# Gated cross-attention block with a shared and routed expert feed-forward

A Trainium2 kernel in raw Bass, and a series of changes to it. Each change is traced through the code, then its result is given.

For each context the kernel normalises context and latent rows, projects queries, keys and values, and runs sixteen heads in `PAIRS` = 8 pairs, splitting many operands into a high and a low part so that three matmuls stand for one. PE, ScalarE, VectorE and Pool each run their own `batch` loop, in which work for the next one or two contexts is interleaved with the current one. A second phase normalises the result, scores a router, and runs one shared and `E` routed experts over `G` token groups, accumulating in `accT` before the final transposes and the gated residual. Eight PSUM banks and a few SBUF slots are reused throughout. Only counting semaphores order the engines, and Pool raises fifteen of them by a starting offset such as `A0` or `C0` before its own per-context work begins.

## The inputs

The reference program's inputs, by name, type and shape:

~~~text
x: float32 [16, 112, 256]
ctx_1024: float32 [16, 375, 256]
g_xattn: float32 [1]
g_ffn: float32 [1]
L0_xattn_Wq: float32 [256, 1024]
L0_xattn_Wkv: float32 [256, 2048]
L0_xattn_Wo: float32 [1024, 256]
L0_xattn_ln1_w: float32 [256]
L0_xattn_ln1_b: float32 [256]
L0_xattn_ln2_w: float32 [256]
L0_xattn_ln2_b: float32 [256]
L0_ffn_gate_w: float32 [4, 256]
L0_ffn_eg: float32 [4, 688, 256]
L0_ffn_eu: float32 [4, 688, 256]
L0_ffn_ed: float32 [4, 256, 688]
L0_ffn_sg: float32 [688, 256]
L0_ffn_su: float32 [688, 256]
L0_ffn_sd: float32 [256, 688]
~~~

## The kernel

This version passes the check below. Parts that the changes do not touch are left out, as marked.

~~~python
from contextlib import ExitStack
import concourse.bass as bass
from concourse import mybir
ALU = mybir.AluOpType
ACT = mybir.ActivationFunctionType
AX = mybir.AxisListType
F32 = mybir.dt.float32
F32R = mybir.dt.float32r
EPS = 1e-5
P = 128
DH = 64
KT = 4
CT = 3
PAIRS = 8
GB = 4
def flamingo_block(nc, x, ctx_in, g_xattn, g_ffn, Wq, Wkv, Wo, ln_wb,
                   gate_wT, gateT, upT, downT, out):
    B, L, D = x.shape
    S = ctx_in.shape[1]
    INNER = Wq.shape[1]
    E1, _, I = gateT.shape
    E = E1 - 1
    C = D // P
    SK = S + L
    KW = (SK + KT - 1) // KT * KT
    KR = KW // KT
    SR = S // CT
    H = INNER // DH
    assert H == 2 * PAIRS and S % CT == 0 and KW - SK == 1 and C == 2
    N = B * L
    GT = GB * L
    G = B // GB
    MS = [116] * 4 + [112] * 2
    MO = [sum(MS[:m]) for m in range(6)]
    M6 = len(MS)
    assert sum(MS) == I
    GUW = 2 * C * I
    FW = GUW + M6 * D
    SPLIT = lambda t: t.bitcast(F32)
    with ExitStack() as life:
        def sem(name):
            return life.enter_context(nc.semaphore(name))
        def sb(stack, name, shape, dt=F32):
            return stack.enter_context(nc.sbuf_tensor(name, shape, dt))
# ... lines 45 to 115 left out
        comb_dram = nc.dram_tensor("comb_dram", (E * B, L), F32, kind="Internal").ap()
        bank = [life.enter_context(nc.psum_tensor(f"bank{i}", [P, 512], F32)) for i in range(8)]
# ... lines 118 to 163 left out
        ROUTED = 12
        def plain(eng):
            eng.sem_inc(waited, 1)
        block = life.enter_context(nc.Block())
        @block.sync
        def _(sp):
            def load_ctx(t):
                if not isinstance(t, int):
                    sp.wait_ge(lat_done, t)
                elif t > 0:
                    sp.wait_ge(lat_done, t)
                sp.dma_start(ctx_raw[:, :, :],
                             ctx_in[bass.ds(t, 1), :, :].rearrange("a (c p) d -> p (a c) d", p=SR)
                             ).then_inc(ctx_loaded, 16)
# ... lines 178 to 197 left out
            def load_expert(k):
                gate = gateT[k, :, :].rearrange("(c p) i -> p c i", p=P)
                up = upT[k, :, :].rearrange("(c p) i -> p c i", p=P)
                for n, w in enumerate((gate, up)):
                    sp.dma_start(raw[:, n * C * I:(n + 1) * C * I].rearrange("p (c i) -> p c i", c=C),
                                 w).then_inc(ffw_in, 16)
                for m0, m1 in ((0, 4), (4, M6)):
                    sp.dma_start(
                        raw[0:MS[m0], GUW + m0 * D:GUW + m1 * D].rearrange("p (m d) -> p m d", d=D),
                        downT[k, MO[m0]:MO[m0] + (m1 - m0) * MS[m0], :].rearrange(
                            "(m p) d -> p m d", p=MS[m0])).then_inc(ffw_in, 16)
            def load_comb(k):
                sp.dma_start(cb[k % 2][:, :],
                             comb_dram[(k - 1) * B:k * B, :].rearrange("b l -> (b l)")
                             .partition_broadcast(P)).then_inc(cb_in[k % 2], 16)
            sp.wait_ge(wv_lo, C)
            sp.wait_ge(wo_lo, 1)
            load_expert(0)
            sp.wait_ge(x1_done, X0 + B)
            sp.dma_start(gw[:, :, :], gate_wT.rearrange("(c p) e -> p c e", p=P)
                         ).then_inc(gw_in, 16)
# ... lines 219 to 231 left out
            QB = B // 4
# ... lines 233 to 238 left out
        def _(pe):
            def three(out_ap, w_hi, w_lo, m_hi, m_lo, start, stop):
                pe.matmul(out_ap, w_hi, m_hi, start=start, stop=False)
                pe.matmul(out_ap, w_hi, m_lo, start=False, stop=False)
                return pe.matmul(out_ap, w_lo, m_hi, start=False, stop=stop)
            def turn_rows(t, c, bank_free):
                pe.wait_ge(rows_done, t + 1)
                for s, at_least in bank_free:
                    pe.wait_ge(s, at_least)
                for r in range(CT + 1):
                    n = SR if r < CT else L
                    mm = pe.transpose(bM[:, r * SR:r * SR + n], rows[0:n, r, c * P:(c + 1) * P],
                                      ident[0:n, 0:n])
                mm.then_inc(kvt_done, 1)
            def project_q(t, half, bank_free):
                pe.wait_ge(xq_done, t + 1)
                for s, at_least in bank_free:
                    pe.wait_ge(s, at_least)
                for i in range(4):
                    j = 4 * half + i
                    for c in range(C):
                        mm = pe.matmul(bM[:, i * L:(i + 1) * L], wq[:, c, j * P:(j + 1) * P],
                                       xq[:, c, :], start=(c == 0), stop=(c == C - 1))
                mm.then_inc(qproj, 1)
            def project_k(t, j):
                if j == 0:
                    pe.wait_ge(kv_lo_done, t + 1)
                    if not (isinstance(t, int) and t == 0):
                        pe.wait_ge(v_out, PAIRS * t)
                else:
                    pe.wait_ge(k_lo_done, PAIRS * t + j)
                for c in range(C):
                    mm = three(bK[:, 0:KW], wkv_h[:, c, j * P:(j + 1) * P],
                               wkv_l[:, c, j * P:(j + 1) * P], kv_h[:, c, :], kv_l[:, c, :],
                               c == 0, c == C - 1)
                mm.then_inc(kproj, 1)
            def project_v(t, i, half):
                last = (i, half) == (PAIRS // 2 - 1, 1)
                to = bK if last else bV
                if last:
                    pe.wait_ge(k_lo_done, PAIRS * (t + 1))
# ... lines 280 to 290 left out
            def scores(b, j):
                pe.wait_ge(k_lo_done, PAIRS * b + j + 1)
                pe.wait_ge(q_lo_done, 2 * b + j // 4 + 1)
                for u in range(2):
                    pe.wait_ge(exped, H * b + 2 * j + u)
                    half = slice(DH * u, DH * (u + 1))
                    three(bS[u][0:L, 0:KW], q_h[half, j, :], q_l[half, j, :],
                          k_h[half, j, :], k_l[half, j, :], True, True).then_inc(scored, 1)
            def turn(b, j):
                for u in range(2):
                    n = H * b + 2 * j + u
                    pe.wait_ge(normed, n + 1)
                    pe.wait_ge(turned_out, n + 1)
                    for s in range(KT):
                        mm = pe.transpose(bT[u][0:KR, s * L:(s + 1) * L],
                                          prob[:, (2 * j + u) % 4, s * KR:(s + 1) * KR],
                                          ident[0:L, 0:L])
                    mm.then_inc(turned, 1)
            def weigh(b, j):
                pe.wait_ge(turned_out, C0 + H * b + 2 * j + 2)
                if j % 2 == 0:
                    pe.wait_ge(v_out, PAIRS * b + j + 2)
                if j % 4 == 0:
                    pe.wait_ge(o_lo_done, O0 + 2 * b + j // 4)
                for s in range(KT):
                    for u in range(2):
                        mm = pe.matmul(bO[DH * u:DH * (u + 1), (j % 4) * L:(j % 4 + 1) * L],
                                       v[:, s, P * j + DH * u:P * j + DH * (u + 1)],
                                       probT[:, (2 * j + u) % 4, s, :],
                                       start=(s == 0), stop=(s == KT - 1))
                mm.then_inc(pv_done, 1)
            def project_out(b, bank_free):
                pe.wait_ge(o_lo_done, O0 + 2 * b + 2)
                for s, at_least in bank_free:
                    pe.wait_ge(s, at_least)
                for j in range(PAIRS):
                    mm = three(bM[0:L, 0:D], o_h[:, j, :], o_l[:, j, :], wo_h[:, j, :],
                               wo_l[:, j, :], j == 0, j == PAIRS - 1)
                mm.then_inc(wo_done, 1)
            def batch(b, next1, next2):
                for j in range(PAIRS):
                    if j > 0:
                        scores(b, j)
                        turn(b, j - 1)
                    if next1:
                        project_k(b + 1, j)
                        if j >= 2:
                            project_v(b + 1, (j - 2) // 2, j % 2)
                    if j > 0:
                        weigh(b, j - 1)
                    if next1 and j == 4:
                        project_q(b + 1, 0, [(x1_done, X0 + b)])
                    if next2 and j == 5:
                        turn_rows(b + 2, 0, [(q_lo_done, 2 * b + 3)])
                    if next2 and j == 6:
                        turn_rows(b + 2, 1, [(val_done, 2 * b + 5)])
                if next1:
                    project_q(b + 1, 1, [(val_done, 2 * b + 6)] if next2
                              else [(q_lo_done, 2 * b + 3)])
                turn(b, PAIRS - 1)
                if next1:
                    project_v(b + 1, 3, 0)
                    project_v(b + 1, 3, 1)
                weigh(b, PAIRS - 1)
                if next1:
                    scores(b + 1, 0)
                project_out(b, [(q_lo_done, 2 * b + 4)] if next1 else [(x1_done, X0 + b)])
            pe.wait_ge(const_set, 4)
            turn_rows(0, 0, [])
            turn_rows(0, 1, [(val_done, 1)])
            pe.wait_ge(wq_in, 16)
            project_q(0, 0, [(val_done, 2)])
            pe.wait_ge(wk_lo, C)
            for j in range(PAIRS):
                project_k(0, j)
                if j == 0:
                    project_q(0, 1, [(q_lo_done, 1)])
                if j == 1:
                    scores(0, 0)
                if j == 2:
                    turn_rows(1, 0, [(q_lo_done, 2)])
                if j == 3:
                    turn_rows(1, 1, [(val_done, 3)])
            pe.wait_ge(wv_lo, C)
            for i in range(PAIRS // 2):
                project_v(0, i, 0)
                project_v(0, i, 1)
            pe.wait_ge(wo_lo, 1)
            with pe.Fori(0, B - 2) as b:
                batch(b, True, True)
            batch(B - 2, True, False)
            batch(B - 1, False, False)
            def turn_ffn(b, u):
                pe.wait_ge(xrow_done, b + 1)
                pe.wait_ge(xn_lo_done, b + 1)
                for c in range(C):
                    mm = pe.transpose(bT[u][:, c * L:(c + 1) * L], xrow[u][:, c * P:(c + 1) * P],
                                      ident[0:L, 0:L])
                mm.then_inc(xt_done, 1)
            def gate_scores(b, u):
                pe.wait_ge(xn_copied, b + 1)
                for c in range(C):
                    mm = pe.matmul(bM[0:L, bass.ds(b * E, E)], xnT[u][:, c, :], gw[:, c, :],
                                   start=(c == 0), stop=(c == C - 1))
                mm.then_inc(gated, 1)
            pe.wait_ge(gw_in, 16)
            with pe.Fori(0, B // 2) as i:
# ... lines 398 to 401 left out
            def hidden(k, wt, g, m):
                n = (k * G + g) * M6 + m
                pe.wait_ge(h_mul, n + 1)
                for part, to, done in ((0, gb, gate_mm), (1, ub, up_mm)):
                    for c in range(C):
                        cols = slice((C * part + c) * I + MO[m], (C * part + c) * I + MO[m] + MS[m])
                        tok = bass.ds(g * GT, GT)
                        mm = three(to[m % 2][0:MS[m], 0:GT], w_h[wt][:, cols], w_l[wt][:, cols],
                                   xn_h[:, c, tok], xn_l[:, c, tok], c == 0, c == C - 1)
                    mm.then_inc(done, 1)
            def down(k, wt, g, m):
                n = (k * G + g) * M6 + m
                pe.wait_ge(h_lo_done, H0 + n + 1)
                if m == 0:
                    pe.wait_ge(y_out, Y0 + C * (k * G + g))
                for c in range(C):
                    cols = slice(GUW + m * D + c * P, GUW + m * D + (c + 1) * P)
                    mm = three(yb[c][:, 0:GT], w_h[wt][0:MS[m], cols], w_l[wt][0:MS[m], cols],
                               h_h[0:MS[m], m, :], h_l[0:MS[m], m, :], m == 0, m == M6 - 1)
                mm.then_inc(down_mm, 1)
            def expert(k, wt):
                pe.wait_ge(ffw_lo, k + 1)
                plain(pe)
                with pe.Fori(0, G) as g:
                    hidden(k, wt, g, 0)
                    hidden(k, wt, g, 1)
                    for m in range(2, M6):
                        if m < M6 - 1:
                            down(k, wt, g, m - 2)
                        hidden(k, wt, g, m)
                    for m in range(M6 - 3, M6):
                        down(k, wt, g, m)
            pe.wait_ge(xn_lo_done, R0 + B)
            expert(0, 0)
            pe.wait_ge(route, ROUTED)
            pe.transpose(bM[0:E * B, 0:L], comb[:, :, :].rearrange("l e b -> l (e b)"),
                         ident[0:L, 0:L]).then_inc(comb_t, 1)
            with pe.Fori(0, E // 2) as i:
                expert(2 * i + 1, 1)
                expert(2 * i + 2, 0)
            pe.wait_ge(acc_done, A0 + C * G * E)
            for b in range(B):
                u = b % 2
                if b >= 2:
                    pe.wait_ge(fin, b - 1)
                for c in range(C):
                    mm = pe.transpose(bT[u][0:L, c * P:(c + 1) * P],
                                      accT[:, c, b * L:(b + 1) * L], ident[:, :])
                mm.then_inc(yt_done, 1)
        @block.scalar
        def _(act):
            def split_w(dst, src, loaded, at_least, done):
                act.wait_ge(loaded, at_least)
                act.activation(dst, src, ACT.Copy).then_inc(done, 1)
            def values_in(t, c):
                act.wait_ge(kvt_done, 2 * t + c + 1)
                if not (isinstance(t, int) and t == 0):
                    act.wait_ge(kv_hi_done, t)
                    act.wait_ge(kv_lo_done, t)
                    act.wait_ge(xq_done, t)
                act.activation(val[:, c, 0:S], bM[:, 0:S], ACT.Identity,
                               bias=lnw[:, 1, c:c + 1], scale=lnw[:, 0, c:c + 1])
                act.activation(val[:, c, S:SK], bM[:, S:SK], ACT.Identity,
                               bias=lnw[:, 3, c:c + 1], scale=lnw[:, 2, c:c + 1]
                               ).then_inc(val_done, 1)
            def keys_hi(t, j):
                act.wait_ge(kproj, PAIRS * t + j + 1)
                act.activation(k_h[:, j, :], bK[:, 0:KW], ACT.Copy).then_inc(k_hi_done, 1)
            def values_out(t, i, half):
                act.wait_ge(vproj, PAIRS * t + 2 * i + half + 1)
                if not (isinstance(t, int) and t == 0):
                    act.wait_ge(pv_done, V0 + PAIRS * (t - 1) + 2 * i + 2)
                src = bK if (i, half) == (PAIRS // 2 - 1, 1) else bV
                act.activation(v[:, 2 * half:2 * half + 2, 2 * P * i:2 * P * (i + 1)],
                               src[0:KR, :].rearrange("p (s n) -> p s n", s=2), ACT.Copy
                               ).then_inc(v_out, 1)
            def queries_hi(t, half):
                act.wait_ge(qproj, 2 * t + half + 1)
                act.activation(q_h[:, 4 * half:4 * half + 4, :],
                               bM[:, 0:4 * L].rearrange("p (j l) -> p j l", j=4), ACT.Copy,
                               scale=DH ** -0.5).then_inc(q_hi_done, 1)
            def exps(b, j):
                for u in range(2):
                    h = 2 * j + u
                    act.wait_ge(maxed, H * b + h + 1)
                    act.wait_ge(turned, H * b + h)
                    act.activation(prob[:, h % 4, 0:SK], bS[u][0:L, 0:SK], ACT.Exp,
                                   bias=nmax[:, h:h + 1], accum_out=rsum[:, h:h + 1]
                                   ).then_inc(exped, 1)
            def heads_hi(b, half):
                act.wait_ge(pv_done, V0 + PAIRS * b + 4 * half + 4)
                act.wait_ge(wo_done, W0 + b)
                act.activation(o_h[:, 4 * half:4 * half + 4, :],
                               bO[:, 0:4 * L].rearrange("p (j l) -> p j l", j=4), ACT.Copy
                               ).then_inc(o_hi_done, 1)
            def batch(b, next1, next2):
                for j in range(PAIRS):
                    if j > 0:
                        exps(b, j)
                    if next1:
                        keys_hi(b + 1, j)
                        if j >= 2:
                            values_out(b + 1, (j - 2) // 2, j % 2)
                        if j == 4:
                            queries_hi(b + 1, 0)
                    if j == 4:
                        heads_hi(b, 0)
                    if next2 and j >= 5 and j < 7:
                        values_in(b + 2, j - 5)
                if next1:
                    queries_hi(b + 1, 1)
                heads_hi(b, 1)
                if next1:
                    values_out(b + 1, 3, 0)
                    values_out(b + 1, 3, 1)
                    exps(b + 1, 0)
            act.wait_ge(small_in, 48)
            act.wait_ge(const_set, 4)
            act.activation(tgate[:, :], gates[:, :], ACT.Tanh).then_inc(tanh_done, 1)
            for c in range(C):
                split_w(wkv_h[:, c, 0:INNER], raw[:, c * INNER:(c + 1) * INNER],
                        wk_in, 16 * C, wk_hi)
            values_in(0, 0)
            values_in(0, 1)
# ... lines 526 to 539 left out
            split_w(wo_h[:, :, :], raw[:, 0:PAIRS * D].rearrange("p (j d) -> p j d", j=PAIRS),
                    wo_in, 16, wo_hi)
            for i in range(PAIRS // 2):
                values_out(0, i, 0)
                values_out(0, i, 1)
            with act.Fori(0, B - 2) as b:
                batch(b, True, True)
            batch(B - 2, True, False)
            batch(B - 1, False, False)
            act.wait_ge(x1_done, X0 + B)
            act.wait_ge(ffw_in, 64)
            act.activation(w_h[0][:, 0:GUW], raw[:, 0:GUW], ACT.Copy)
            act.activation(w_h[0][0:MS[0], GUW:GUW + 4 * D], raw[0:MS[0], GUW:GUW + 4 * D],
                           ACT.Copy)
            act.activation(w_h[0][0:MS[4], GUW + 4 * D:FW], raw[0:MS[4], GUW + 4 * D:FW],
                           ACT.Copy).then_inc(ffw_hi, 1)
            with act.Fori(0, B // 2) as i:
                for u in range(2):
                    b = 2 * i + u
                    act.wait_ge(xt_done, R0 + b + 1)
                    src = bT[u][:, 0:C * L].rearrange("p (c l) -> p c l", c=C)
                    act.activation(xn_h[:, :, bass.ds(b * L, L)], src, ACT.Copy
                                   ).then_inc(xn_hi_done, 1)
                    act.wait_ge(gated, G0 + b)
                    act.activation(xnT[u][:, :, :], src, ACT.Copy).then_inc(xn_copied, 1)
            act.wait_ge(route, 2)
            act.activation(ex[:, :, :], lg[:, :, :], ACT.Exp).then_inc(route_exp, 1)
            def expert(k, wt, shared, more):
                with act.Fori(0, G) as g:
                    for m in range(M6):
                        n = (k * G + g) * M6 + m
                        act.wait_ge(gate_mm, n + 1)
                        act.wait_ge(h_mul, n + 1)
                        act.activation(sl[0:MS[m], m % 2, :], gb[m % 2][0:MS[m], 0:GT], ACT.Silu
                                       ).then_inc(silu_done, 1)
                        if more and m in (2, 3):
                            if m == 2:
                                act.wait_ge(ffw_in, 64 * (k + 2))
                                act.wait_ge(down_mm, D0 + M6 * G * k)
                                act.activation(w_h[1 - wt][:, bass.ds(g * I, I)],
                                               raw[:, bass.ds(g * I, I)], ACT.Copy)
                            else:
                                cols = bass.ds(g * D + GUW, D)
                                act.activation(w_h[1 - wt][0:MS[0], cols], raw[0:MS[0], cols],
                                               ACT.Copy).then_inc(ffw_piece, 1)
                    if shared:
                        act.wait_ge(down_mm, D0 + (k * G + g + 1) * M6)
                        for c in range(C):
                            act.activation(accT[:, c, bass.ds(g * GT, GT)], yb[c][:, 0:GT],
                                           ACT.Copy).then_inc(y_out, 1)
                if more:
                    act.activation(w_h[1 - wt][0:MS[4], GUW + 4 * D:FW],
                                   raw[0:MS[4], GUW + 4 * D:FW], ACT.Copy).then_inc(ffw_hi, 1)
# ... lines 593 to 598 left out
        def _(dve):
            TILES = [(SR, r) for r in range(CT)] + [(L, CT)]
            def row_stats(t):
                dve.wait_ge(ctx_loaded, 16 * (t + 1))
                xt = x1[:, bass.ds(t, 1), :].rearrange("p a d -> p (a d)")
                for n, r in TILES:
                    i = dve.bn_stats(st[0:n, r, :], ctx_raw[:, r, :] if r < CT else xt)
                i.then_inc(stats, 1)
                dve.wait_ge(stats, t + 1)
                plain(dve)
                for n, r in TILES:
                    i = dve.bn_aggr(mv[0:n, r, :], st[0:n, r, :])
                i.then_inc(aggr, 1)
                dve.wait_ge(aggr, t + 1)
                dve.tensor_scalar(ve[:, 0:CT], mv[:, 0:CT, 1], EPS, None, ALU.add)
                dve.tensor_scalar(ve[0:L, CT:CT + 1], mv[0:L, CT, 1:2], EPS, None, ALU.add
                                  ).then_inc(var_eps, 1)
            def row_norm(t):
                dve.wait_ge(rstd_done, t + 1)
                if not (isinstance(t, int) and t == 0):
                    dve.wait_ge(kvt_done, 2 * t)
                xt = x1[:, bass.ds(t, 1), :].rearrange("p a d -> p (a d)")
                for n, r in TILES:
                    i = dve.tensor_scalar(rows[0:n, r, :], ctx_raw[:, r, :] if r < CT else xt,
                                          mv[0:n, r, 0:1], rstd[0:n, r:r + 1],
                                          ALU.subtract, ALU.mult)
                i.then_inc(lat_done, 1)
                dve.wait_ge(lat_done, t + 1)
                dve.bn_stats(lst[:, :], rows[0:L, CT, :]).then_inc(lstats, 1)
                dve.wait_ge(lstats, t + 1)
                plain(dve)
                dve.bn_aggr(lmv[:, :], lst[:, :]).then_inc(laggr, 1)
                dve.wait_ge(laggr, t + 1)
                dve.tensor_scalar(lve[:, :], lmv[:, 1:2], EPS, None, ALU.add
                                  ).then_inc(lvar_eps, 1)
            def latent_norm(t):
                dve.wait_ge(lrstd_done, t + 1)
                dve.tensor_scalar(rows[0:L, CT, :], rows[0:L, CT, :], lmv[:, 0:1], lrstd[:, 0:1],
                                  ALU.subtract, ALU.mult).then_inc(rows_done, 1)
            def split_lo(dst, full, hi, waits, done):
                for s, at_least in waits:
                    dve.wait_ge(s, at_least)
                dve.tensor_tensor(dst, full, SPLIT(hi), ALU.subtract).then_inc(done, 1)
            def values_in_hi(t):
                dve.wait_ge(val_done, 2 * t + 2)
                if not (isinstance(t, int) and t == 0):
                    dve.wait_ge(vproj, PAIRS * t)
                dve.tensor_copy(kv_h[:, :, :], val[:, :, :]).then_inc(kv_hi_done, 1)
            def keys_lo(t, j):
                split_lo(k_l[:, j, :], bK[:, 0:KW], k_h[:, j, :],
                         [(k_hi_done, PAIRS * t + j + 1)], k_lo_done)
            def queries_lo(t, half):
                dve.wait_ge(q_hi_done, 2 * t + half + 1)
                js = slice(4 * half, 4 * half + 4)
                dve.scalar_tensor_tensor(q_l[:, js, :],
                                         bM[:, 0:4 * L].rearrange("p (j l) -> p j l", j=4),
                                         DH ** -0.5, SPLIT(q_h[:, js, :]), ALU.mult, ALU.subtract
                                         ).then_inc(q_lo_done, 1)
            def maxima(b, j):
                for u in range(2):
                    h = 2 * j + u
                    dve.wait_ge(scored, H * b + h + 1)
                    dve.tensor_reduce(nmax[:, h:h + 1], bS[u][0:L, 0:SK], AX.X, ALU.max,
                                      negate=True).then_inc(maxed, 1)
            def invert(b, h):
                dve.wait_ge(exped, S0 + H * b + h + 1)
                dve.reciprocal(rinv[:, h:h + 1], rsum[:, h:h + 1]).then_inc(inverted, 1)
            def turned_copy(b, h):
                dve.wait_ge(turned, T0 + H * b + h + 1)
                dve.wait_ge(pv_done, PAIRS * b + h // 2 + 1)
                dve.tensor_copy(probT[:, h % 4, :, :],
                                bT[h % 2][0:KR, 0:KT * L].rearrange("p (s l) -> p s l", s=KT)
                                ).then_inc(turned_out, 1)
            def heads_lo(b, half):
                js = slice(4 * half, 4 * half + 4)
                split_lo(o_l[:, js, :], bO[:, 0:4 * L].rearrange("p (j l) -> p j l", j=4),
                         o_h[:, js, :], [(o_hi_done, 2 * b + half + 1)], o_lo_done)
            def residual(b):
                dve.wait_ge(wo_done, W0 + b + 1)
                xb = x1[:, bass.ds(b, 1), :].rearrange("p a d -> p (a d)")
                dve.scalar_tensor_tensor(xb, bM[0:L, 0:D], tgate[0:L, 0:1], xb,
                                         ALU.mult, ALU.add).then_inc(x1_done, 1)
                dve.wait_ge(x1_done, X0 + b + 1)
                dve.bn_stats(ffn_st[:, bass.ds(b, 1), :].rearrange("p a s -> p (a s)"), xb
                             ).then_inc(fstats, 1)
            def batch(b, next1, next2):
                for j in range(PAIRS):
                    if j > 0:
                        maxima(b, j)
                        turned_copy(b, 2 * j - 2)
                        turned_copy(b, 2 * j - 1)
                        invert(b, 2 * j)
                        invert(b, 2 * j + 1)
                    if next1:
                        keys_lo(b + 1, j)
                        if j == 4:
                            queries_lo(b + 1, 0)
                    if j == 4:
                        heads_lo(b, 0)
                    if next2:
                        if j == 2:
                            row_stats(b + 2)
                        if j == 3:
                            row_norm(b + 2)
                        if j == 4:
                            latent_norm(b + 2)
                if next1:
                    queries_lo(b + 1, 1)
                turned_copy(b, H - 2)
                turned_copy(b, H - 1)
                heads_lo(b, 1)
                if next2:
                    values_in_hi(b + 2)
                if next1:
                    maxima(b + 1, 0)
                    invert(b + 1, 0)
                    invert(b + 1, 1)
                residual(b)
            dve.wait_ge(x_in, 16)
            row_stats(0)
            row_norm(0)
            latent_norm(0)
            for c in range(C):
# ... lines 722 to 725 left out
            for j in range(PAIRS):
                keys_lo(0, j)
                if j == 0:
                    queries_lo(0, 1)
                    row_stats(1)
                if j == 1:
                    maxima(0, 0)
                    invert(0, 0)
                    invert(0, 1)
                    row_norm(1)
                    latent_norm(1)
            values_in_hi(1)
# ... lines 738 to 746 left out
            dve.wait_ge(faggr, 1)
            dve.tensor_scalar(ffn_ve[:, :], ffn_mv[:, :, 1], EPS, None, ALU.add
                              ).then_inc(fve_done, 1)
            dve.wait_ge(frstd, 1)
            with dve.Fori(0, B // 2) as i:
                for u in range(2):
# ... lines 753 to 755 left out
                    dve.tensor_scalar(xrow[u][:, :], xb,
                                      ffn_mv[:, bass.ds(b, 1), 0:1].rearrange("p a s -> p (a s)"),
                                      ffn_rstd[:, bass.ds(b, 1)],
                                      ALU.subtract, ALU.mult).then_inc(xrow_done, 1)
                for u in range(2):
                    b = 2 * i + u
                    tok = bass.ds(b * L, L)
                    split_lo(xn_l[:, :, tok], bT[u][:, 0:C * L].rearrange("p (c l) -> p c l", c=C),
                             xn_h[:, :, tok], [(xn_copied, b + 1)], xn_lo_done)
            step = [0]
            def routed(i):
                i.then_inc(route, 1)
                step[0] += 1
                dve.wait_ge(route, step[0])
            def over_e(ap):
                return ap.unsqueeze(2).broadcast_to((L, B, E))
            dve.wait_ge(gated, G0 + B)
            routed(dve.tensor_reduce(lmax[:, :], bM[0:L, 0:B * E].rearrange("p (b e) -> p b e", e=E),
                                     AX.X, ALU.max))
# ... lines 775 to 798 left out
            def expert(k, wt, turn):
                shared = isinstance(k, int)
                if not shared:
                    dve.wait_ge(cb_in[wt], 16 * turn)
                    plain(dve)
                with dve.Fori(0, G) as g:
                    for m in range(M6):
                        n = (k * G + g) * M6 + m
                        dve.wait_ge(silu_done, n + 1)
                        dve.wait_ge(up_mm, n + 1)
                        dve.wait_ge(h_lo_done, n + 1)
                        dve.tensor_tensor(hf[0:MS[m], m % 2, :], ub[m % 2][0:MS[m], 0:GT],
                                          sl[0:MS[m], m % 2, :], ALU.mult).then_inc(h_mul, 1)
                        dve.wait_ge(h_mul, H0 + n + 1)
                        dve.wait_ge(down_mm, D0 + M6 * (k * G + g))
                        dve.tensor_copy(h_h[0:MS[m], m, :], hf[0:MS[m], m % 2, :]
                                        ).then_inc(h_hi_done, 1)
                    if not shared:
                        dve.wait_ge(down_mm, D0 + (k * G + g + 1) * M6)
                        dve.wait_ge(acc_done, A0 + C * ((k - 1) * G + g))
                        for c in range(C):
                            dve.tensor_tensor(ytmp[:, c, :], yb[c][:, 0:GT],
                                              cb[wt][:, bass.ds(g * GT, GT)], ALU.mult
                                              ).then_inc(y_out, 1)
            expert(0, 0, 0)
# ... lines 824 to 828 left out
            with dve.Fori(0, B // 2) as i:
                for u in range(2):
# ... lines 831 to 833 left out
                    dve.scalar_tensor_tensor(xb, bT[u][0:L, 0:D], tgate[0:L, 1:2], xb,
                                             ALU.mult, ALU.add).then_inc(fin, 1)
        @block.gpsimd
        def _(pool):
# ... lines 838 to 842 left out
            pool.affine_select(out=ident[:, :], in_=ident[:, :], compare_op=ALU.not_equal,
                               fill=1.0, base=0, pattern=[[-1, P]], channel_multiplier=1
                               ).then_inc(const_set, 1)
            for s, start in ((exped, S0), (turned, T0), (turned_out, C0), (pv_done, V0),
                             (o_lo_done, O0), (x1_done, X0), (wo_done, W0), (xt_done, R0),
                             (xn_lo_done, R0), (gated, G0), (h_mul, H0), (h_lo_done, H0),
                             (down_mm, D0), (y_out, Y0), (acc_done, A0)):
                pool.sem_inc(s, start)
            pool.wait_ge(const_set, 4)
            def power(dst, src, cols):
                return pool.tensor_tensor(dst, src, cols, ALU.pow)
            def row_rstd(t):
                pool.wait_ge(var_eps, t + 1)
                power(rstd[:, 0:CT], ve[:, 0:CT], neghalf[0:SR, 0:CT])
                power(rstd[0:L, CT:CT + 1], ve[0:L, CT:CT + 1], neghalf[0:L, 0:1]
                      ).then_inc(rstd_done, 1)
            def latent_rstd(t):
                pool.wait_ge(lvar_eps, t + 1)
                power(lrstd[:, :], lve[:, :], neghalf[0:L, 0:1]).then_inc(lrstd_done, 1)
            def normalise(b, j):
                for u in range(2):
                    h = 2 * j + u
                    pool.wait_ge(inverted, H * b + h + 1)
                    plain(pool)
                    pool.tensor_scalar(prob[:, h % 4, 0:SK], prob[:, h % 4, 0:SK],
                                       rinv[:, h:h + 1], 1.0, ALU.mult, ALU.mult
                                       ).then_inc(normed, 1)
            def queries_in(t):
                pool.wait_ge(val_done, 2 * t + 2)
                if not (isinstance(t, int) and t == 0):
                    pool.wait_ge(qproj, 2 * t)
                    plain(pool)
                pool.tensor_copy(xq[:, :, :], val[:, :, S:SK]).then_inc(xq_done, 1)
            def values_in_lo(t):
                pool.wait_ge(kv_hi_done, t + 1)
                pool.tensor_tensor(kv_l[:, :, :], val[:, :, :], SPLIT(kv_h[:, :, :]),
                                   ALU.subtract).then_inc(kv_lo_done, 1)
            def batch(b, next1, next2):
                for j in range(PAIRS):
                    if j > 0:
                        normalise(b, j)
                    if next2 and j == 2:
                        row_rstd(b + 2)
                    if next2 and j == 3:
                        latent_rstd(b + 2)
                if next2:
                    values_in_lo(b + 2)
                    queries_in(b + 2)
                if next1:
                    normalise(b + 1, 0)
            row_rstd(0)
            latent_rstd(0)
            queries_in(0)
# ... lines 896 to 917 left out
            def lo_part(wt, n, cols):
                return pool.tensor_tensor(w_l[wt][0:n, cols], raw[0:n, cols],
                                          SPLIT(w_h[wt][0:n, cols]), ALU.subtract)
# ... lines 921 to 923 left out
            def expert(k, wt, shared, more):
                with pool.Fori(0, G) as g:
                    for m in range(M6):
                        n = (k * G + g) * M6 + m
                        pool.wait_ge(h_hi_done, n + 1)
                        pool.tensor_tensor(h_l[0:MS[m], m, :], hf[0:MS[m], m % 2, :],
                                           SPLIT(h_h[0:MS[m], m, :]), ALU.subtract
                                           ).then_inc(h_lo_done, 1)
                        if more and m == 3:
                            pool.wait_ge(ffw_piece, k * G + g + 1)
                            lo_part(1 - wt, P, bass.ds(g * I, I))
                            lo_part(1 - wt, MS[0], bass.ds(g * D + GUW, D))
                    if not shared:
                        for c in range(C):
                            acc = accT[:, c, bass.ds(g * GT, GT)]
                            pool.wait_ge(y_out, Y0 + C * (k * G + g) + c + 1)
                            pool.tensor_tensor(acc, acc, ytmp[:, c, :], ALU.add
                                               ).then_inc(acc_done, 1)
                if more:
                    pool.wait_ge(ffw_hi, k + 2)
                    lo_part(1 - wt, MS[4], slice(GUW + 4 * D, FW)).then_inc(ffw_lo, 1)
# ... lines 945 to 949 left out
def kernel(x, ctx_1024, g_xattn, g_ffn, L0_xattn_Wq, L0_xattn_Wkv, L0_xattn_Wo, L0_xattn_ln1_w,
# ... lines 951 to 955 left out
    def experts(shared, routed):
        both = np.concatenate([np.asarray(shared)[None], np.asarray(routed)])
        return both.transpose(0, 2, 1)
# ... lines 959 to 968 left out
    for name, a in ins:
        a = np.ascontiguousarray(a)
        arrays[f"in_{name}"] = a
        aps.append(nc.dram_tensor(f"in_{name}", a.shape, mybir.dt.from_np(a.dtype),
                                  kind="ExternalInput").ap())
    shape = np.asarray(x).shape
    out = nc.dram_tensor("out_x", shape, F32, kind="ExternalOutput").ap()
# ... lines 976 to 979 left out
~~~

## The check

Each version is built for the chip and then run in the instruction-level simulator with its race detector on. The run must end, and the outputs must be finite and agree with the reference within bounds. A version can fail by a data race (a PSUM bank conflict among them), a semaphore race, a deadlock, NaN or inf, wrong values, a read of memory that it has not written, or a refusal by the build. The simulator fills memory that was never written with NaN and refuses most reads of bytes that still belong to an earlier tile.

## Change 1, to the kernel above

~~~diff
--- before.py
+++ after.py
@@ -439,7 +439,7 @@
             with pe.Fori(0, E // 2) as i:
                 expert(2 * i + 1, 1)
                 expert(2 * i + 2, 0)
-            pe.wait_ge(acc_done, A0 + C * G * E)
+            pe.wait_ge(acc_done, C * G * E)
             for b in range(B):
                 u = b % 2
                 if b >= 2:
@@ -490,7 +490,8 @@
                                    ).then_inc(exped, 1)
             def heads_hi(b, half):
                 act.wait_ge(pv_done, V0 + PAIRS * b + 4 * half + 4)
-                act.wait_ge(wo_done, W0 + b)
+                if not (isinstance(b, int) and b == 0):
+                    act.wait_ge(wo_done, b)
                 act.activation(o_h[:, 4 * half:4 * half + 4, :],
                                bO[:, 0:4 * L].rearrange("p (j l) -> p j l", j=4), ACT.Copy
                                ).then_inc(o_hi_done, 1)
@@ -510,10 +511,10 @@
                         values_in(b + 2, j - 5)
                 if next1:
                     queries_hi(b + 1, 1)
+                    values_out(b + 1, 3, 0)
+                    values_out(b + 1, 3, 1)
                 heads_hi(b, 1)
                 if next1:
-                    values_out(b + 1, 3, 0)
-                    values_out(b + 1, 3, 1)
                     exps(b + 1, 0)
             act.wait_ge(small_in, 48)
             act.wait_ge(const_set, 4)
@@ -546,7 +547,7 @@
                 batch(b, True, True)
             batch(B - 2, True, False)
             batch(B - 1, False, False)
-            act.wait_ge(x1_done, X0 + B)
+            act.wait_ge(x1_done, B)
             act.wait_ge(ffw_in, 64)
             act.activation(w_h[0][:, 0:GUW], raw[:, 0:GUW], ACT.Copy)
             act.activation(w_h[0][0:MS[0], GUW:GUW + 4 * D], raw[0:MS[0], GUW:GUW + 4 * D],
~~~

The change drops the starting offsets from PE's final `acc_done` wait and from ScalarE's `wo_done` and `x1_done` waits, and moves the last two `values_out` calls ahead of `heads_hi(b, 1)`. Two things are to be checked: whether the final transposes read `accT` only after Pool's last accumulation, and whether ScalarE writes `w_h[0]` only after every earlier use of that memory has ended.

`pool.sem_inc(s, start)` raises `acc_done` by `A0`. After that Pool's add into `accT` raises it once per `c`, group and routed expert, so the full count is `A0 + C * G * E`. PE now waits for `C * G * E`, which is reached while at least one add is outstanding. The last add, for `c` = 1 of the last group, follows VectorE's product that reads `yb[1]`. The add before it waited only for the product that reads `yb[0]`.

PE can therefore begin the output transposes while VectorE still reads `yb[1]`. `bM` and pairs of `gb`, `ub`, `yb` and `bT` are nine names on eight banks, so some share a bank, and the lines that assign the banks are left out. If `bT[0]` lies on the bank of `yb[1]`, its first transpose meets that read. The Trainium skill's "PSUM — Partial Sum Buffer" makes such unordered access a collision. The `accT` columns of the last add are a second fault, which needs no shared bank, but they belong to the last group, while the transposes begin with `b` = 0.

At `w_h[0]`, the `pv_done` wait in `heads_hi(B - 1, 1)` already covers PE through `weigh(B - 1, 7)`. The failure does not rest on that place.

Verdict: it fails with a data race.

Result: the version failed with a data race.

~~~text
PsumBankConflict: PSUM bank conflict (core 0): PE WRITE(bank2) and the earlier DVE READ(bank2) both use PSUM bank 2, partitions 0-31, and nothing orders them: the earlier instruction is DVE instruction #1638 and engine PE is only synchronized with DVE instructions through #1637. Two engines may not access one 2048-byte PSUM bank within the same 32-partition quadrant at the same time, reads included and whether or not their bytes overlap (here partitions 0-127 on DVE and 0-111 on PE): the bank is one single-ported RAM per partition and the hardware does not arbitrate. On trn2 the NEFF runs to completion and NRT reports TRAINIUM_NC_ERROR_TYPE_PSUM_COLLISION (NRT_EXEC_COMPLETED_WITH_ERR, code 1004), a colliding read can return corrupted data and a colliding Activation or DVE write is mostly dropped; measured for every pairing of a PE write, an Activation read or write and a DVE read or write in one block, clean across quadrants and across banks. Order the two with a semaphore wait, or put them on different banks. (neuron-cc's scheduler fences such pairs, in a pass concourse does not run; Tile serializes the accesses to each PSUM bank.)
[cut]
~~~

## Change 2, to the kernel above

~~~diff
--- before.py
+++ after.py
@@ -560,7 +560,7 @@
                     src = bT[u][:, 0:C * L].rearrange("p (c l) -> p c l", c=C)
                     act.activation(xn_h[:, :, bass.ds(b * L, L)], src, ACT.Copy
                                    ).then_inc(xn_hi_done, 1)
-                    act.wait_ge(gated, G0 + b)
+                    act.wait_ge(gated, b)
                     act.activation(xnT[u][:, :, :], src, ACT.Copy).then_inc(xn_copied, 1)
             act.wait_ge(route, 2)
             act.activation(ex[:, :, :], lg[:, :, :], ACT.Exp).then_inc(route_exp, 1)
@@ -569,13 +569,13 @@
                     for m in range(M6):
                         n = (k * G + g) * M6 + m
                         act.wait_ge(gate_mm, n + 1)
-                        act.wait_ge(h_mul, n + 1)
+                        act.wait_ge(h_mul, n)
                         act.activation(sl[0:MS[m], m % 2, :], gb[m % 2][0:MS[m], 0:GT], ACT.Silu
                                        ).then_inc(silu_done, 1)
                         if more and m in (2, 3):
                             if m == 2:
                                 act.wait_ge(ffw_in, 64 * (k + 2))
-                                act.wait_ge(down_mm, D0 + M6 * G * k)
+                                act.wait_ge(down_mm, M6 * G * k)
                                 act.activation(w_h[1 - wt][:, bass.ds(g * I, I)],
                                                raw[:, bass.ds(g * I, I)], ACT.Copy)
                             else:
~~~

The change lowers three kinds of ScalarE wait, dropping `G0` from the `gated` wait and `D0` from the `down_mm` wait, and waiting for `h_mul` at `n` instead of `n + 1`. Two things are to be checked: whether each Silu overwrites its `sl` slot only after VectorE's earlier product has read it, and whether `w_h[1 - wt]` is overwritten only after the previous expert's matmuls have read it.

The Silu of step `n` writes slot `m % 2` of `sl`. `M6` is 6, so `n` and `m` share parity and the slot's previous reader is the product of step `n - 2`. Ahead of the Silu stands `act.wait_ge(gate_mm, n + 1)`, and `gate_mm` is not among the semaphores with a start. Its increment `n + 1` comes from `hidden` at step `n`, which PE runs only after `pe.wait_ge(h_mul, n + 1)`. That is the level ScalarE itself asked for in the kernel above, so `h_mul` already stands there when the Silu starts.

`w_h[1 - wt]` was last read by expert `k - 1`, ending with its `down` calls in the last group. ScalarE first overwrites it at `g` = 0, `m == 2`, after the `gate_mm` wait for `hidden(k, wt, 0, 2)`. On PE that call follows all of expert `k - 1`, and the Trainium skill's "TensorE: Matmul & The Clock Gate" states that matmuls complete in program order. The old readers are finished whatever `D0` is. Expert 0 has no predecessor, and its wait for zero has the form of `scores(0, 0)` on `exped`. The `gated` wait guards `xnT[u]`, last read by `gate_scores` for context `b - 2`. The `xt_done` wait at `R0 + b + 1`, ahead of it, needs `turn_ffn` for context `b`, which PE runs one trip later, so that read is over too.

Verdict: it passes the check.

Result: the version passed the check.

## Change 3, to the kernel above

This one passes the check and is taken as given; a later change starts from it.

~~~diff
--- before.py
+++ after.py
@@ -490,7 +490,8 @@
                                    ).then_inc(exped, 1)
             def heads_hi(b, half):
                 act.wait_ge(pv_done, V0 + PAIRS * b + 4 * half + 4)
-                act.wait_ge(wo_done, W0 + b)
+                if not (isinstance(b, int) and b == 0):
+                    act.wait_ge(wo_done, b)
                 act.activation(o_h[:, 4 * half:4 * half + 4, :],
                                bO[:, 0:4 * L].rearrange("p (j l) -> p j l", j=4), ACT.Copy
                                ).then_inc(o_hi_done, 1)
@@ -510,10 +511,10 @@
                         values_in(b + 2, j - 5)
                 if next1:
                     queries_hi(b + 1, 1)
+                    values_out(b + 1, 3, 0)
+                    values_out(b + 1, 3, 1)
                 heads_hi(b, 1)
                 if next1:
-                    values_out(b + 1, 3, 0)
-                    values_out(b + 1, 3, 1)
                     exps(b + 1, 0)
             act.wait_ge(small_in, 48)
             act.wait_ge(const_set, 4)
@@ -546,7 +547,7 @@
                 batch(b, True, True)
             batch(B - 2, True, False)
             batch(B - 1, False, False)
-            act.wait_ge(x1_done, X0 + B)
+            act.wait_ge(x1_done, B)
             act.wait_ge(ffw_in, 64)
             act.activation(w_h[0][:, 0:GUW], raw[:, 0:GUW], ACT.Copy)
             act.activation(w_h[0][0:MS[0], GUW:GUW + 4 * D], raw[0:MS[0], GUW:GUW + 4 * D],
@@ -560,7 +561,7 @@
                     src = bT[u][:, 0:C * L].rearrange("p (c l) -> p c l", c=C)
                     act.activation(xn_h[:, :, bass.ds(b * L, L)], src, ACT.Copy
                                    ).then_inc(xn_hi_done, 1)
-                    act.wait_ge(gated, G0 + b)
+                    act.wait_ge(gated, b)
                     act.activation(xnT[u][:, :, :], src, ACT.Copy).then_inc(xn_copied, 1)
             act.wait_ge(route, 2)
             act.activation(ex[:, :, :], lg[:, :, :], ACT.Exp).then_inc(route_exp, 1)
@@ -685,10 +686,10 @@
                 for j in range(PAIRS):
                     if j > 0:
                         maxima(b, j)
+                        invert(b, 2 * j)
                         turned_copy(b, 2 * j - 2)
+                        invert(b, 2 * j + 1)
                         turned_copy(b, 2 * j - 1)
-                        invert(b, 2 * j)
-                        invert(b, 2 * j + 1)
                     if next1:
                         keys_lo(b + 1, j)
                         if j == 4:
@@ -696,19 +697,19 @@
                     if j == 4:
                         heads_lo(b, 0)
                     if next2:
+                        if j == 0:
+                            row_stats(b + 2)
+                        if j == 1:
+                            row_norm(b + 2)
                         if j == 2:
-                            row_stats(b + 2)
-                        if j == 3:
-                            row_norm(b + 2)
-                        if j == 4:
                             latent_norm(b + 2)
                 if next1:
                     queries_lo(b + 1, 1)
                 turned_copy(b, H - 2)
                 turned_copy(b, H - 1)
-                heads_lo(b, 1)
                 if next2:
                     values_in_hi(b + 2)
+                heads_lo(b, 1)
                 if next1:
                     maxima(b + 1, 0)
                     invert(b + 1, 0)
@@ -865,8 +866,7 @@
                     pool.wait_ge(inverted, H * b + h + 1)
                     plain(pool)
                     pool.tensor_scalar(prob[:, h % 4, 0:SK], prob[:, h % 4, 0:SK],
-                                       rinv[:, h:h + 1], 1.0, ALU.mult, ALU.mult
-                                       ).then_inc(normed, 1)
+                                       rinv[:, h:h + 1], None, ALU.mult).then_inc(normed, 1)
             def queries_in(t):
                 pool.wait_ge(val_done, 2 * t + 2)
                 if not (isinstance(t, int) and t == 0):
@@ -881,9 +881,9 @@
                 for j in range(PAIRS):
                     if j > 0:
                         normalise(b, j)
-                    if next2 and j == 2:
+                    if next2 and j == 0:
                         row_rstd(b + 2)
-                    if next2 and j == 3:
+                    if next2 and j == 1:
                         latent_rstd(b + 2)
                 if next2:
                     values_in_lo(b + 2)
~~~

## Change 4, on top of change 3

This one passes the check and is taken as given; later changes start from it.

~~~diff
--- before.py
+++ after.py
@@ -490,8 +490,7 @@
                                    ).then_inc(exped, 1)
             def heads_hi(b, half):
                 act.wait_ge(pv_done, V0 + PAIRS * b + 4 * half + 4)
-                if not (isinstance(b, int) and b == 0):
-                    act.wait_ge(wo_done, b)
+                act.wait_ge(wo_done, W0 + b)
                 act.activation(o_h[:, 4 * half:4 * half + 4, :],
                                bO[:, 0:4 * L].rearrange("p (j l) -> p j l", j=4), ACT.Copy
                                ).then_inc(o_hi_done, 1)
@@ -547,7 +546,7 @@
                 batch(b, True, True)
             batch(B - 2, True, False)
             batch(B - 1, False, False)
-            act.wait_ge(x1_done, B)
+            act.wait_ge(x1_done, X0 + B)
             act.wait_ge(ffw_in, 64)
             act.activation(w_h[0][:, 0:GUW], raw[:, 0:GUW], ACT.Copy)
             act.activation(w_h[0][0:MS[0], GUW:GUW + 4 * D], raw[0:MS[0], GUW:GUW + 4 * D],
@@ -561,7 +560,7 @@
                     src = bT[u][:, 0:C * L].rearrange("p (c l) -> p c l", c=C)
                     act.activation(xn_h[:, :, bass.ds(b * L, L)], src, ACT.Copy
                                    ).then_inc(xn_hi_done, 1)
-                    act.wait_ge(gated, b)
+                    act.wait_ge(gated, G0 + b)
                     act.activation(xnT[u][:, :, :], src, ACT.Copy).then_inc(xn_copied, 1)
             act.wait_ge(route, 2)
             act.activation(ex[:, :, :], lg[:, :, :], ACT.Exp).then_inc(route_exp, 1)
~~~

## Change 5, on top of change 4

~~~diff
--- before.py
+++ after.py
@@ -339,7 +339,7 @@
                     if j > 0:
                         weigh(b, j - 1)
                     if next1 and j == 4:
-                        project_q(b + 1, 0, [(x1_done, X0 + b)])
+                        project_q(b + 1, 0, [(x1_done, b)])
                     if next2 and j == 5:
                         turn_rows(b + 2, 0, [(q_lo_done, 2 * b + 3)])
                     if next2 and j == 6:
@@ -354,7 +354,7 @@
                 weigh(b, PAIRS - 1)
                 if next1:
                     scores(b + 1, 0)
-                project_out(b, [(q_lo_done, 2 * b + 4)] if next1 else [(x1_done, X0 + b)])
+                project_out(b, [(q_lo_done, 2 * b + 4)] if next1 else [(x1_done, b)])
             pe.wait_ge(const_set, 4)
             turn_rows(0, 0, [])
             turn_rows(0, 1, [(val_done, 1)])
@@ -382,7 +382,7 @@
             batch(B - 1, False, False)
             def turn_ffn(b, u):
                 pe.wait_ge(xrow_done, b + 1)
-                pe.wait_ge(xn_lo_done, b + 1)
+                pe.wait_ge(xn_lo_done, b)
                 for c in range(C):
                     mm = pe.transpose(bT[u][:, c * L:(c + 1) * L], xrow[u][:, c * P:(c + 1) * P],
                                       ident[0:L, 0:L])
~~~

The change drops `X0` from the two `x1_done` waits that guard `bM` on PE and lowers the `xn_lo_done` wait in `turn_ffn` by one. Two things are to be checked: whether `project_q` and `project_out` overwrite `bM` only after `residual` of the preceding batch has read it, and whether `turn_ffn` overwrites `bT[u]` only after the `xn_l` split has read its earlier contents.

`residual(b)` reads `bM`, raises `x1_done`, and then VectorE itself waits at `dve.wait_ge(x1_done, X0 + b + 1)`. No later VectorE instruction starts before that read is finished. On PE, `project_q(b + 1, 0, ...)` follows `weigh(b, 3)`, which waits for `turned_out` at `C0 + H * b + 8`. The eighth copy, `turned_copy(b, 7)`, is in VectorE's batch `b`, after `residual(b - 1)`. The lowered wait in `project_out` is used only for batch `B - 1`. There `o_lo_done` at `O0 + 2 * b + 2` needs `heads_lo(b, 1)`, also behind `residual(b - 1)`. Both writes to `bM` stay ordered.

`turn_ffn(b, u)` overwrites `bT[u]`, last split for context `b - 2`. It still waits for `xrow_done` at `b + 1`, a count without a start, given by context `b`'s `xrow` write. VectorE issues that write one trip after the split of `b - 2`, and the Trainium skill's "PSUM — Partial Sum Buffer" calls its queue strict FIFO. That split had waited for `xn_copied` at `b - 1`, so ScalarE's reads of the bank are over too. Contexts 0 and 1 follow the last `turned_copy` in the same queue.

Verdict: it passes the check.

Result: the version passed the check.
